# A change to a kernel

A Trainium2 kernel in raw Bass. Each change is traced through the code before it is run; then its result is given, and at the end why.

## The inputs

From the reference program:

~~~python
kernel_name = 'mk_lm_tower_d1_tok_ids256_r4_ae6283'
~~~

The reference program's inputs, by name, type and shape:

~~~text
x: int32 [2, 2048]
L0_tok_shared_embedding: float32 [12504, 64]
L0_tok_hash_weights_table: float32 [25000, 2]
L0_attn_Q: float32 [8, 64, 64]
L0_attn_E: float32 [8, 64, 64]
L0_ffn_ln1_w: float32 [64]
L0_ffn_ln2_w: float32 [64]
L0_ffn_wq: float32 [64, 64]
L0_ffn_wk: float32 [32, 64]
L0_ffn_wv: float32 [32, 64]
L0_ffn_wo: float32 [64, 64]
L0_ffn_router_w: float32 [8, 64]
L0_ffn_w1: float32 [8, 170, 64]
L0_ffn_w2: float32 [8, 64, 170]
L0_ffn_w3: float32 [8, 170, 64]
~~~

## The kernel

This version passes the check below. Parts that the changes do not touch are left out, as marked.

~~~python
from contextlib import ExitStack
import concourse.bass as bass
from concourse import mybir
F32 = mybir.dt.float32
BF16 = mybir.dt.bfloat16
I32 = mybir.dt.int32
U32 = mybir.dt.uint32
ALU = mybir.AluOpType
ACT = mybir.ActivationFunctionType
AX = mybir.AxisListType.X
P = 128
C = 64
NB, T = 2, 2048
BLK = 512
TPB = BLK // P
NBLK = NB * T // BLK
BPS = T // BLK
NT = NB * T // P
LH = 8
NPAIR = LH // 2
NH, NKV, HD = 4, 2, 16
VW = 32
NQK = (NH + NKV) * HD
NTERM = 6
KSC = NTERM * HD
KROWS = KSC + 3
QPART = [0, 0, 1, 1, 0, 2]
KPART = [0, 1, 0, 1, 2, 0]
NE, HID = 8, 170
EW = 32
NHID = NE * HID
NKT = (NHID + P - 1) // P
HASHP, HASHM, IC, NSPECIAL, VOCAB = 100003, 12500, 4, 4, 25000
HASH_A, HASH_B = (12345, 20011), (6789, 54321)
EPS_LN, EPS_RMS = 1e-5, 1e-6
NEG = -1e30
def at(n, k=1, per=1):
    return per * n + k + 1
def wait(eng, s, value):
    if not (isinstance(value, int) and value < 2):
        eng.wait_ge(s, value)
def bcast(ap, n):
    return ap.unsqueeze(len(ap.shape)).to_broadcast([*ap.shape, n])
def program(nc, ids, table, hash_w, lq, le, ln1, ln2, wqk, wrot, wv, wo, wr, w1, w3, w2, sel, cos, sin, out):
    with ExitStack() as ctx:
        def sb(name, shape, dt=F32):
            return ctx.enter_context(nc.sbuf_tensor(name, shape, dt))
        sems = []
        def sem(name, first=1):
            s = ctx.enter_context(nc.semaphore(name))
            if first:
                sems.append(s)
            return s
        ps = ctx.enter_context(nc.psum_tensor("ps", [P, 8, 512], F32))
        bank = [ps[:, i, :] for i in range(8)]
        parts_dram = nc.dram_tensor("qk_parts", (NBLK, NQK, 3, BLK), BF16, kind="Internal").ap()
# ... lines 57 to 63 left out
        Vn = sb("Vn", [P, NT, NKV * VW])
# ... lines 65 to 81 left out
        AB = sb("AB", [P, 2, BLK], BF16)
# ... lines 83 to 98 left out
        def weight3(name, n):
            return sb(name, [P, 3, n], BF16)
# ... lines 101 to 117 left out
        pexp = sb("pexp", [P, 2, NH, BLK])
# ... lines 119 to 130 left out
        WT = rp[:, :, :].bitcast(BF16).rearrange("p a (s t) -> p (a s) t", s=2)
# ... lines 132 to 139 left out
        rows_ok = sem("rows_ok")
        gathered = sem("gathered", first=0)
        emb_used = sem("emb_used")
        var_r = [sem(f"var_r{i}") for i in range(3)]
        xr_ok, x1_ok, split_ok, stacked, ab_ok = ([sem(f"{x}{i}") for i in range(2)] for x in ("xr_ok", "x1_ok", "split_ok", "stacked", "ab_ok"))
        sd_r = [sem(f"sd_r{i}") for i in range(3)]
        rr_ok, sum_ok = sem("rr_ok"), sem("sum_ok")
# ... lines 147 to 158 left out
        out_done = sem("out_done")
        qs_free = sem("qs_free")
        mx_ps, mx_ok, m3_ok, mt_ps, mrow_ok, m_in = sem("mx_ps"), sem("mx_ok"), sem("m3_ok"), sem("mt_ps"), sem("mrow_ok"), sem("m_in")
        st_ps, exp_ok, pv_ok = sem("st_ps"), sem("exp_ok"), sem("pv_ok")
        yT_ps, yT_ok, yn_ps, yn_ok = sem("yT_ps"), sem("yT_ok"), sem("yn_ps"), sem("yn_ok")
        xb_ok, xb1_ok, sb_ok, stb, abb_ok = sem("xb_ok"), sem("xb1_ok"), sem("sb_ok"), sem("stb"), sem("abb_ok")
        wo_ps, wo_ok = sem("wo_ps"), sem("wo_ok")
        var2_ok, sd2_ok = sem("var2_ok"), sem("sd2_ok")
        lg_ps, lg_ok, lm_ok, pe_ok, w_ok = sem("lg_ps"), sem("lg_ok"), sem("lm_ok"), sem("pe_ok"), sem("w_ok")
        WT_ps, WT_ok = sem("WT_ps"), sem("WT_ok")
        gu_ps, wb_ps, sg_ok, hu_ok, hh_ok, w2_done = sem("gu_ps"), sem("wb_ps"), sem("sg_ok"), sem("hu_ok"), sem("hh_ok"), sem("w2_done")
        eT_ok, en_ps, en_ok, fin_ok = sem("eT_ok"), sem("en_ps"), sem("en_ok"), sem("fin_ok")
        block = ctx.enter_context(nc.Block())
        outv = out.rearrange("b (t p) c -> p (b t) c", p=P)
        WEIGHTS = [(lq, lq3, NPAIR * P), (wqk, wqk3[:, :, 0:NQK], NQK), (wrot, wqk3[:, :, NQK:], NQK), (wv, wv3, NKV * HD),
                   (wo, wo3, C), (wr, wr3, NE), (w1, w13, NHID), (w3, w33, NHID)]
        WEIGHTS_A = 4
        STEPS = [(i, s) for i in range(NBLK) for s in range(TPB * (i % BPS + 1))]
        LAST = [max(g for g, (i, _) in enumerate(STEPS) if i == k) for k in range(NBLK)]
        UNITS = [(j, t, h, c) for j in range(NBLK) for t in range(TPB) for h in range(NH) for c in range(j % BPS + 1)]
        U_END = [sum(1 for u in UNITS if u[0] <= j) for j in range(NBLK)]
        def plan_units():
            due = [(LAST[j - 1] - 2, U_END[j]) for j in range(2, NBLK)]
            done, out = U_END[1], []
            for g in range(len(STEPS)):
                ahead = [-(-(u - done) // (d - g)) for d, u in due if d > g]
                n = max([0, *ahead])
                out.append((done, done + n))
                done += n
            return out
        IN_STEP = plan_units()
        EVENTS = [[] for _ in range(len(STEPS) + 8)]
        for j in range(2, NBLK):
            g = next(g for g, (_, u) in enumerate(IN_STEP) if u >= U_END[j])
            EVENTS[g + 1].append(("row", j))
        for i in range(NBLK):
            for d, e in enumerate(("norm", "y_copy", "y_stack", "y_product", "y_sum")):
                EVENTS[LAST[i] + 1 + d].append((e, i))
        ROOT = LAST[BPS - 1] + 6
        EVENTS[ROOT].append(("root", 0))
        EVENTS[ROOT + 1].append(("inverse", 0))
        for i, g in enumerate((2, 5, 10, 13)):
            for d, e in enumerate(("x_norm", "x_copy", "x_stack", "x_product", "x_keep")):
                EVENTS[ROOT + g + d].append((e, i))
        for d, e in ((20, "top_exp"), (21, "top_two")):
            EVENTS[ROOT + d].append((e, 0))
        for i in range(BPS):
            EVENTS[ROOT + 28 + i].append(("turn", i))
        EVENTS[-1] += [("root", 1), ("inverse", 1)]
        EVENTS_C = [[(e, i) for i in range(BPS + 2 * n, BPS + 2 * n + 2) for e in ("x_norm", "x_copy", "x_stack", "x_product", "x_keep")]
                    for n in range(2)]
        EVENTS_C.append([("top_exp", 1), ("top_two", 1)])
        EVENTS_C.append([("turn", i) for i in range(BPS, NBLK)])
        ROUND = {(e[0], i): r for r, (e, i) in enumerate([x for ev in (*EVENTS, *EVENTS_C) for x in ev if x[0] in ("y_copy", "x_copy")])}
        @block.sync
        def _(sp):
            for s in sems:
                sp.sem_inc(s, 1)
            sp.dma_start(xid[:, :], ids).then_inc(consts_in, 16)
            sp.dma_start(leS[:, :, :], le).then_inc(consts_in, 16)
            sp.dma_start(ln1b[:, :], ln1.to_broadcast([P, C])).then_inc(consts_in, 16)
            sp.dma_start(ln2b[:, :], ln2.to_broadcast([P, C])).then_inc(consts_in, 16)
            sp.dma_start(w2S[:, :, :], w2).then_inc(consts_in, 16)
            sp.dma_start(selb[:, :], sel).then_inc(consts_in, 16)
            def load_weights(first, last):
                for i in range(first, last):
                    src, _, n = WEIGHTS[i]
                    wait(sp, weight_free, at(i - 1))
                    sp.dma_start(wtmp[:, 0:n], src).then_inc(weight_in, 16)
            load_weights(0, WEIGHTS_A)
            with sp.Fori(0, NBLK) as n:
                sp.wait_ge(rope_ok, at(n, 0, 2))
                sp.dma_start(csb[:, 0, :], cos[:, bass.ts(n, BLK)]).then_inc(cs_in, 16)
                sp.dma_start(csb[:, 1, :], sin[:, bass.ts(n, BLK)]).then_inc(cs_in, 16)
                sp.wait_ge(parts_ok, at(n))
                sp.dma_start(parts_dram[bass.ts(n, 1), :, :, :].rearrange("a p s t -> (a p) s t"), qkp[:, :, :]).then_inc(parts_out, 16)
                sp.wait_ge(parts_out, at(n, 16, 16))
                for g in range(NTERM):
                    src = parts_dram[bass.ts(n, 1), 0:NH * HD, QPART[g], :].rearrange("a (h d) t -> d (a h) t", d=HD)
                    sp.dma_start(Qs[g * HD:(g + 1) * HD, bass.ts(n, 1), :, :].rearrange("p a h t -> p (a h) t"), src).then_inc(qk_in, 16)
                    src = parts_dram[bass.ts(n, 1), NH * HD:NQK, KPART[g], :].rearrange("a (h d) t -> d (a h) t", d=HD)
                    sp.dma_start(Ks[g * HD:(g + 1) * HD, bass.ts(n, 1), :, :].rearrange("p a h t -> p (a h) t"), src).then_inc(qk_in, 16)
            sp.wait_ge(qk_in, at(NBLK - 1, 12 * 16, 12 * 16))
            load_weights(WEIGHTS_A, len(WEIGHTS))
            with sp.Fori(0, NBLK) as n:
                sp.wait_ge(fin_ok, at(n))
                sp.dma_start(outv[:, bass.ts(n, TPB), :], fin[:, :, :]).then_inc(out_done, 16)
            sp.wait_ge(out_done, at(NBLK - 1, 16, 16))
        @block.gpsimd
        def _(pool):
            nc.gpsimd.memset(ident[:, :], 0.0)
            nc.gpsimd.memset(keep_t_ge_u[:, :], 1.0)
            nc.gpsimd.memset(Vn[:, :, :], 0.0)
            pool.drain()
            nc.gpsimd.memset(Ks[KSC:KROWS, :, :, :], 1.0)
# ... lines 254 to 273 left out
            def gather(n):
                wait(pool, emb_used, at(n, 0))
                for t in range(TPB):
                    for h in range(2):
                        pool.indirect_dma_start(emb[:, t, h, :], None, table,
                                                bass.IndirectOffsetOnAxis(ap=rows[:, n * TPB + t, h:h + 1], axis=0)).then_inc(gathered, 16)
                    pool.indirect_dma_start(embw[:, t, :], None, hash_w,
                                            bass.IndirectOffsetOnAxis(ap=rows[:, n * TPB + t, 2:3], axis=0)).then_inc(gathered, 16)
            def rotated(n):
                pool.wait_ge(rope_ok, at(n, 2, 2))
                wait(pool, parts_out, at(n, 0, 16))
                g.tensor_tensor(rp[:, 0, :], rp[:, 1, :], rp[:, 2, :], ALU.add)
                g.tensor_tensor(qkp[:, 0, :], rp[:, 1, :], rp[:, 2, :], ALU.add).then_inc(sum_ok, 1)
                pool.drain()
                g.tensor_tensor(rp[:, 3, :], rp[:, 0, :], qkp[:, 0, :], ALU.subtract)
                g.tensor_tensor(qkp[:, 1, :], rp[:, 0, :], qkp[:, 0, :], ALU.subtract)
                pool.drain()
                g.tensor_tensor(qkp[:, 2, :], rp[:, 3, :], qkp[:, 1, :], ALU.subtract).then_inc(parts_ok, 1)
# ... lines 292 to 313 left out
        def _(act):
            a = nc.scalar
            def split_copies(n, i, src):
                act.wait_ge(xr_ok[i], at(n))
                if i == 0:
                    wait(act, stacked[0], at(n - 1))
                    wait(act, stacked[1], at(n - 2))
                else:
                    if isinstance(n, int) and n == NBLK - 1:
                        act.wait_ge(stacked[1], at(n - 1))
                    else:
                        act.wait_ge(stacked[0], at(n + 1))
                a.activation(Sx[:, :, 0:C], src, ACT.Copy)
                a.activation(Sx[:, :, 2 * C:3 * C], src, ACT.Copy).then_inc(x1_ok[i], 1)
            def sqrt(n, i):
                act.wait_ge(var_r[i], at(n))
                a.activation(st[:, 2 + i, :], st[:, 2 + i, :], ACT.Sqrt).then_inc(sd_r[i], 1)
            def evac_ab(n, i):
                act.wait_ge(stacked[i], at(n))
                if i == 0:
                    wait(act, v_ps, at(n - 2))
                elif not (isinstance(n, int) and n == NBLK - 1):
                    act.wait_ge(qh_ps, at(n + 1, NPAIR, NPAIR))
                else:
                    act.wait_ge(v_ps, at(n - 1))
                a.activation(AB[:, :, :], bank[0].bitcast(BF16).rearrange("p (s t) -> p s t", s=2), ACT.Copy).then_inc(ab_ok[i], 1)
            def g_copy(n, c):
                act.wait_ge(g_ps, at(n, c + 1, TPB))
                a.activation(Gs[:, :, c * P:(c + 1) * P], bank[6 + c % 2].rearrange("p (a t) -> p a t", a=NPAIR),
                             ACT.Copy).then_inc(g_ok, 1)
            def v_copy(n):
                act.wait_ge(v_ps, at(n))
                act.wait_ge(v_ps, 1)
                a.activation(Vn[:, bass.ts(n, TPB), :].rearrange("p t (g w) -> p t g w", g=NKV)[:, :, :, 0:HD],
                             bank[1][:, 0:TPB * NKV * HD].rearrange("p (t g d) -> p t g d", t=TPB, g=NKV),
                             ACT.Copy).then_inc(v_ok, 1)
# ... lines 350 to 384 left out
            v_copy(NBLK - 1)
            def row(j):
                act.wait_ge(mt_ps, at(j))
                wait(act, m_in, at(j, 0, 48))
                a.activation(mrow[:, :], bank[6].bitcast(BF16)[0:3 * NH * TPB, 0:P], ACT.Copy).then_inc(mrow_ok, 1)
                act.wait_ge(mrow_ok, at(j))
                for g in range(3):
                    act.dma_start(Qs[KSC + g:KSC + g + 1, j, :, :].rearrange("p h (i t) -> p (h i) t", t=P),
                                  mrow[g * NH * TPB:(g + 1) * NH * TPB, :]).then_inc(m_in, 16)
            def norm(i):
                act.wait_ge(pv_ok, at(LAST[i]))
                wait(act, yn_ps, at(i - 1))
                a.activation(yT[:, :], bank[7], ACT.Copy).then_inc(yT_ok, 1)
            def first_split(r, src):
                wait(act, stb, at(r - 1))
                a.activation(Sx[:, :, 0:C], src, ACT.Copy)
                a.activation(Sx[:, :, 2 * C:3 * C], src, ACT.Copy).then_inc(xb1_ok, 1)
            def y_copy(i):
                act.wait_ge(yn_ok, at(i))
                first_split(ROUND["y", i], y_all[:, i * TPB:(i + 1) * TPB, :])
            def x_copy(i):
                act.wait_ge(xb_ok, at(i))
                first_split(ROUND["x", i], hn[:, :, :])
            def stack_copy(r, dst, misc):
                act.wait_ge(stb, at(r))
                a.activation(dst, bank[misc].bitcast(BF16).rearrange("p (s t) -> p s t", s=2), ACT.Copy).then_inc(abb_ok, 1)
            def y_stack(i):
                wait(act, wo_ps, at(i - 1))
                stack_copy(ROUND["y", i], AB[:, :, :], 6)
            def x_stack(i):
                stack_copy(ROUND["x", i], ABf[:, i, :, :], 6 if i < BPS else 7)
            def root(b):
                act.wait_ge(var2_ok, at(b))
                part = var2[:, b * (T // P):(b + 1) * (T // P)]
                a.activation(part, part, ACT.Sqrt).then_inc(sd2_ok, 1)
            def top_exp(b):
                act.wait_ge(lm_ok, at(b))
                part = slice(b * (T // P), (b + 1) * (T // P))
                a.activation(pr[:, part, :], lg[:, part, :], ACT.Exp).then_inc(pe_ok, 1)
            def turn(i):
                act.wait_ge(WT_ps, at(i))
                a.activation(WT[:, i, :], bank[6 if i < BPS else 7].bitcast(BF16)[0:3 * EW, 0:BLK], ACT.Copy).then_inc(WT_ok, 1)
            does = {"row": row, "norm": None, "y_copy": y_copy, "x_copy": x_copy, "y_stack": y_stack, "x_stack": x_stack,
                    "root": root, "top_exp": top_exp, "turn": turn}
            def events(found):
                for e, i in found:
                    if does.get(e):
                        does[e](i)
            row(0)
            row(1)
            act.wait_ge(parts_ok, at(NBLK - 1))
            for g, (i, s) in enumerate(STEPS):
                off = max(0, s - TPB * (i % BPS)) * P
                for hp in range(2):
                    act.wait_ge(st_ps, at(g, hp + 1, 2))
                    wait(act, pv_ok, at(g - 2))
                    a.activation(pexp[:, g % 2, 2 * hp:2 * hp + 2, off:], ps[:, 2 * hp:2 * hp + 2, off:], ACT.Exp,
                                 scale=float(HD) ** -0.5).then_inc(exp_ok, 1)
                events(EVENTS[g])
                if g == LAST[i]:
                    norm(i)
            for found in EVENTS[len(STEPS):]:
                events(found)
            def finish_copy(n):
                act.wait_ge(w2_done, at(n, NKT, NKT))
                wait(act, en_ps, at(n - 1))
                a.activation(yT[:, :], bank[6], ACT.Copy).then_inc(eT_ok, 1)
            def experts(n, q, found=()):
                for j in range(NKT):
                    m = min(P, NHID - j * P)
                    slot = (q + j) % 2
                    act.wait_ge(gu_ps, at(n, j + 1, NKT))
                    wait(act, hu_ok, at(n, j - 1, NKT))
                    a.activation(sg[0:m, slot, :], bank[slot][0:m, :], ACT.Silu).then_inc(sg_ok, 1)
                    if j == 0 and not (isinstance(n, int) and n == 0):
                        finish_copy(n - 1)
                    events(found[2 * j:2 * j + 2])
                events(found[2 * NKT:])
            experts(0, 0, EVENTS_C[0])
            experts(1, 1, EVENTS_C[1])
            experts(2, 0, EVENTS_C[2])
            experts(3, 1, EVENTS_C[3])
            with act.Fori(2, NBLK // 2) as p:
                experts(2 * p, 0)
# ... lines 469 to 471 left out
        def _(dve):
# ... lines 473 to 479 left out
            for s in range(1, NB + 1):
                v.memset(keep[:, s * BPS - 1:s * BPS], 0.0)
            dve.wait_ge(consts_in, at(0, 96, 16))
            v.tensor_scalar(dig[:, 0, :], xid[:, :], 63, None, ALU.bitwise_and)
            v.tensor_scalar(dig[:, 1, :], xid[:, :], 6, 63, ALU.logical_shift_right, ALU.bitwise_and)
            v.tensor_scalar(dig[:, 2, :], xid[:, :], 12, None, ALU.logical_shift_right)
            dve.drain()
            def reduce_mod(m):
# ... lines 488 to 535 left out
            def mean_square(n, i, x, eps):
                v.tensor_tensor(sq[:, :, :], x, x, ALU.mult)
                dve.drain()
                v.tensor_reduce(st[:, 1, :], sq[:, :, :], AX, ALU.add)
                dve.drain()
                v.tensor_scalar(st[:, 2 + i, :], st[:, 1, :], 1.0 / C, eps, ALU.mult, ALU.add).then_inc(var_r[i], 1)
            def inverse(n, i):
                dve.wait_ge(sd_r[i], at(n))
                v.reciprocal(st[:, 2 + i, :], st[:, 2 + i, :])
                dve.drain()
            def center(dst, x):
                v.tensor_reduce(st[:, 0, :], x, AX, ALU.add)
                dve.drain()
                v.tensor_scalar(st[:, 0, :], st[:, 0, :], -1.0 / C, None, ALU.mult)
                dve.drain()
                v.tensor_tensor(dst, x, bcast(st[:, 0, :], C), ALU.add)
                dve.drain()
            def split_rest(n, i, x):
                dve.wait_ge(x1_ok[i], at(n))
                v.tensor_tensor(res[:, :, :], x, Sx[:, :, 0:C], ALU.subtract)
                v.tensor_tensor(Sx[:, :, C:2 * C], x, Sx[:, :, 0:C], ALU.subtract)
                dve.drain()
                v.tensor_tensor(Sx[:, :, 3 * C:4 * C], res[:, :, :], Sx[:, :, C:2 * C], ALU.subtract).then_inc(split_ok[i], 1)
                dve.drain()
            def block_of(x, n):
                return x[:, bass.ds(n * TPB, TPB), :]
            def prep_embed(n):
                h0 = block_of(h_all, n)
                dve.wait_ge(gathered, 16 * 3 * TPB * (n + 1))
                v.tensor_tensor(t2[:, :, :, :], emb[:, :, :, :], bcast(embw[:, :, :], C), ALU.mult).then_inc(emb_used, 1)
                dve.drain()
                v.tensor_tensor(h0, t2[:, :, 0, :], t2[:, :, 1, :], ALU.add)
                dve.drain()
                center(xp, h0)
                mean_square(n, 0, xp, EPS_LN)
            def prep_norm(n):
                inverse(n, 0)
                v.tensor_tensor(rn[:, :, :], xp, bcast(st[:, 2, :], C), ALU.mult).then_inc(xr_ok[0], 1)
                dve.drain()
                split_rest(n, 0, rn[:, :, :])
            def post_add(n):
                h = block_of(h_all, n).rearrange("p (s m) d -> p m s d", s=2)
                dve.wait_ge(on_ps, at(n))
                v.tensor_tensor(h, h, bank[5][:, 0:2 * P].rearrange("p (m s d) -> p m s d", m=2, s=2), ALU.add).then_inc(on_ok, 1)
                dve.drain()
            def post_center(n):
                center(xc[:, :, :], block_of(h_all, n))
                mean_square(n, 1, xc[:, :, :], EPS_LN)
            def post_norm(n):
                inverse(n, 1)
                v.tensor_tensor(block_of(x_all, n), xc[:, :, :], bcast(st[:, 3, :], C), ALU.mult)
                dve.drain()
                mean_square(n, 2, block_of(x_all, n), EPS_RMS)
            def post_split(n):
                inverse(n, 2)
                v.tensor_tensor(xc[:, :, :], block_of(x_all, n), bcast(st[:, 4, :], C), ALU.mult)
                dve.drain()
                v.tensor_tensor(hn[:, :, :], xc[:, :, :], ln1b[:, :].unsqueeze(1).to_broadcast([P, TPB, C]), ALU.mult).then_inc(xr_ok[1], 1)
                dve.drain()
                split_rest(n, 1, hn[:, :, :])
            def post_rotate(n):
                dve.wait_ge(qk_ps, at(n))
                dve.wait_ge(cs_in, at(n, 32, 32))
                wait(dve, sum_ok, at(n, 0))
                v.tensor_tensor(rp[:, 1, :], bank[2][0:NQK, :], csb[:, 0, :], ALU.mult).then_inc(rope_ok, 1)
                v.tensor_tensor(rp[:, 2, :], bank[3][0:NQK, :], csb[:, 1, :], ALU.mult).then_inc(rope_ok, 1)
            def omega_mask(n, c):
                for e in range(2):
                    dve.wait_ge(om_ps, at(n, 2 * c + e + 1, 2 * TPB))
                    wait(dve, g_ps, at(n, c, TPB))
                    v.tensor_tensor(om[:, e, :, :], bank[4 + e].rearrange("p (a t) -> p a t", a=NPAIR),
                                    keep_t_ge_u[:, :].unsqueeze(1).to_broadcast([P, NPAIR, P]), ALU.mult).then_inc(om_ok, 1)
            def double_r(n):
                wait(dve, g_ps, at(n, 0, TPB))
                v.tensor_copy(rr[:, :, 0:C], rn[:, :, :]).then_inc(rr_ok, 1)
                v.tensor_copy(rr[:, :, C:2 * C], rn[:, :, :]).then_inc(rr_ok, 1)
# ... lines 612 to 656 left out
            post_norm(NBLK - 1)
            def maxima(first, last):
                for u in range(first, last):
                    j, t, h, c = UNITS[u]
                    k = j % BPS
                    w = BLK if c < k else (t + 1) * P
                    dve.wait_ge(mx_ps, at(u))
                    v.tensor_reduce(mxc[:, h, t, c:c + 1], bank[4 + u % 2][:, 0:w], AX, ALU.max).then_inc(mx_ok, 1)
                    if u + 1 < U_END[j]:
                        continue
                    dve.drain()
                    if k:
                        v.tensor_reduce(mneg[:, 0, :], mxc[:, :, :, 0:k + 1].rearrange("p h i c -> p (h i) c"), AX, ALU.max, negate=True)
                    else:
                        v.tensor_scalar(mneg[:, 0, :], mxc[:, :, :, 0].rearrange("p h i -> p (h i)"), -1.0, None, ALU.mult)
                    dve.drain()
                    wait(dve, mt_ps, at(j - 1))
                    v.tensor_copy(m3[:, 0, :], mneg[:, 0, :])
                    dve.drain()
                    v.tensor_tensor(mneg[:, 1, :], mneg[:, 0, :], m3[:, 0, :], ALU.subtract)
                    v.tensor_tensor(m3[:, 1, :], mneg[:, 0, :], m3[:, 0, :], ALU.subtract)
                    dve.drain()
                    v.tensor_tensor(m3[:, 2, :], mneg[:, 1, :], m3[:, 1, :], ALU.subtract).then_inc(m3_ok, 1)
                    dve.drain()
# ... lines 681 to 684 left out
            maxima(U_END[0], U_END[1])
            def norm(i):
                dve.wait_ge(yn_ps, at(i))
                yn = bank[6].rearrange("p (t h w) -> p t h w", t=TPB, h=NH)
                v.reciprocal(rden[:, :, :], yn[:, :, :, HD])
                dve.drain()
                v.tensor_tensor(y_all[:, i * TPB:(i + 1) * TPB, :].rearrange("p t (h d) -> p t h d", h=NH),
                                yn[:, :, :, 0:HD], bcast(rden[:, :, :], HD), ALU.mult).then_inc(yn_ok, 1)
                dve.drain()
            def later_splits(r, x):
                dve.wait_ge(xb1_ok, at(r))
                v.tensor_tensor(res[:, :, :], x, Sx[:, :, 0:C], ALU.subtract)
                v.tensor_tensor(Sx[:, :, C:2 * C], x, Sx[:, :, 0:C], ALU.subtract)
                dve.drain()
                v.tensor_tensor(Sx[:, :, 3 * C:4 * C], res[:, :, :], Sx[:, :, C:2 * C], ALU.subtract).then_inc(sb_ok, 1)
                dve.drain()
            def y_copy(i):
                later_splits(ROUND["y", i], y_all[:, i * TPB:(i + 1) * TPB, :])
            def x_copy(i):
                later_splits(ROUND["x", i], hn[:, :, :])
            def y_sum(i):
                x = x_all[:, i * TPB:(i + 1) * TPB, :]
                dve.wait_ge(wo_ps, at(i))
                v.tensor_tensor(x, x, bank[6][:, 0:TPB * C].rearrange("p (t c) -> p t c", t=TPB), ALU.add).then_inc(wo_ok, 1)
                dve.drain()
                v.tensor_tensor(sq[:, :, :], x, x, ALU.mult)
                dve.drain()
                v.tensor_reduce(var2[:, i * TPB:(i + 1) * TPB], sq[:, :, :], AX, ALU.add)
                dve.drain()
            def root(b):
                part = var2[:, b * (T // P):(b + 1) * (T // P)]
                v.tensor_scalar(part, part, 1.0 / C, EPS_RMS, ALU.mult, ALU.add).then_inc(var2_ok, 1)
            def inverse_root(b):
                part = var2[:, b * (T // P):(b + 1) * (T // P)]
                dve.wait_ge(sd2_ok, at(b))
                v.reciprocal(part, part)
                dve.drain()
            def x_norm(i):
                v.tensor_tensor(xc[:, :, :], x_all[:, i * TPB:(i + 1) * TPB, :], bcast(var2[:, i * TPB:(i + 1) * TPB], C), ALU.mult)
                dve.drain()
                v.tensor_tensor(hn[:, :, :], xc[:, :, :], ln2b[:, :].unsqueeze(1).to_broadcast([P, TPB, C]), ALU.mult).then_inc(xb_ok, 1)
                dve.drain()
            def x_keep(i):
                dve.wait_ge(lg_ps, at(i))
                v.tensor_copy(lg[:, i * TPB:(i + 1) * TPB, :],
                              bank[6 if i < BPS else 7][:, 0:TPB * NE].rearrange("p (t c) -> p t c", t=TPB)).then_inc(lg_ok, 1)
                dve.drain()
            def top_exp(b):
                part = slice(b * (T // P), (b + 1) * (T // P))
                v.tensor_reduce(cols[:, 0, part], lg[:, part, :], AX, ALU.max)
                dve.drain()
                v.tensor_tensor(lg[:, part, :], lg[:, part, :], bcast(cols[:, 0, part], NE), ALU.subtract).then_inc(lm_ok, 1)
                dve.drain()
            def top_two(b):
                part = slice(b * (T // P), (b + 1) * (T // P))
                rk = rank[:, :].unsqueeze(1).to_broadcast([P, T // P, NE])
# ... lines 741 to 748 left out
                for i in range(2):
                    v.tensor_reduce(c_[1 + i], p_, AX, ALU.max)
                    dve.drain()
                    v.tensor_tensor(t_, p_, bcast(c_[1 + i], NE), ALU.is_equal)
                    dve.drain()
                    v.tensor_tensor(t_, t_, rk, ALU.mult)
                    dve.drain()
                    v.tensor_reduce(c_[0], t_, AX, ALU.max)
                    dve.drain()
                    v.tensor_tensor(t_, t_, bcast(c_[0], NE), ALU.is_equal)
                    dve.drain()
                    if i == 0:
                        v.tensor_tensor(w_, t_, p_, ALU.mult)
                        dve.drain()
                        v.scalar_tensor_tensor(p_, t_, -2.0, p_, ALU.mult, ALU.add)
                        dve.drain()
                    else:
                        v.tensor_tensor(t_, t_, p_, ALU.mult)
                        dve.drain()
                        v.tensor_tensor(w_, t_, w_, ALU.add)
                        v.scalar_tensor_tensor(c_[0], c_[1], 1e-9, c_[2], ALU.add, ALU.add)
                        dve.drain()
                v.reciprocal(c_[3], c_[0])
                dve.drain()
                v.tensor_tensor(w_, w_, bcast(c_[3], NE), ALU.mult)
                dve.drain()
                v.tensor_copy(w3s[:, part, 0, 0:NE], w_)
                dve.drain()
                v.tensor_tensor(t_, w_, w3s[:, part, 0, 0:NE], ALU.subtract)
                v.tensor_tensor(w3s[:, part, 1, 0:NE], w_, w3s[:, part, 0, 0:NE], ALU.subtract)
                dve.drain()
                v.tensor_tensor(w3s[:, part, 2, 0:NE], t_, w3s[:, part, 1, 0:NE], ALU.subtract).then_inc(w_ok, 1)
                dve.drain()
            does = {"norm": norm, "y_copy": y_copy, "x_copy": x_copy, "y_sum": y_sum, "root": root, "inverse": inverse_root,
                    "x_norm": x_norm, "x_keep": x_keep, "top_exp": top_exp, "top_two": top_two}
            def events(found):
                for e, i in found:
                    if does.get(e):
                        does[e](i)
            for g in range(len(STEPS)):
                maxima(*IN_STEP[g])
                events(EVENTS[g])
            for found in EVENTS[len(STEPS):]:
                events(found)
            def finish(n):
                dve.wait_ge(en_ps, at(n))
                en = bank[7].rearrange("p (t s c) -> p t s c", t=TPB, s=2)
                v.tensor_tensor(xc[:, :, :], block_of(x_all, n), en[:, :, 0, :], ALU.add)
                dve.drain()
                v.tensor_tensor(sq[:, :, :], xc[:, :, :], en[:, :, 1, :], ALU.add).then_inc(en_ok, 1)
                dve.drain()
                wait(dve, out_done, at(n, 0, 16))
                v.tensor_tensor(fin[:, :, :], sq[:, :, :], block_of(h_all, n), ALU.add).then_inc(fin_ok, 1)
                dve.drain()
            def experts(n, q, found=()):
                for j in range(NKT):
                    m = min(P, NHID - j * P)
                    slot = (q + j) % 2
                    dve.wait_ge(sg_ok, at(n, j + 1, NKT))
                    v.tensor_tensor(hu[0:m, slot, :], sg[0:m, slot, :], bank[2 + slot][0:m, :], ALU.mult).then_inc(hu_ok, 1)
                    dve.drain()
                    dve.wait_ge(wb_ps, at(n, j + 1, NKT))
                    wait(dve, w2_done, at(n, j - 1, NKT))
                    v.tensor_tensor(hh[0:m, slot, :], hu[0:m, slot, :], bank[4 + slot][0:m, :], ALU.mult).then_inc(hh_ok, 1)
                    if j == 3 and not (isinstance(n, int) and n == 0):
                        finish(n - 1)
                    events(found[2 * j:2 * j + 2])
                events(found[2 * NKT:])
            experts(0, 0, EVENTS_C[0])
            experts(1, 1, EVENTS_C[1])
            experts(2, 0, EVENTS_C[2])
            experts(3, 1, EVENTS_C[3])
            with dve.Fori(2, NBLK // 2) as p:
                experts(2 * p, 0)
# ... lines 823 to 825 left out
        def _(pe):
            mm = nc.tensor.matmul
            def stack_transposes(n, i):
                pe.wait_ge(split_ok[i], at(n))
                if i == 0:
                    wait(pe, ab_ok[1], at(n - 2))
                elif isinstance(n, int) and n == NBLK - 1:
                    pe.wait_ge(ab_ok[1], at(n - 1))
                else:
                    pe.wait_ge(ab_ok[0], at(n + 1))
                dst = bank[0].bitcast(BF16).rearrange("p (s t) -> p s t", s=2)
                for t in range(TPB):
                    for s in range(2):
                        last = nc.tensor.transpose(dst[:, s, t * P:(t + 1) * P], Sx[:, t, s * P:(s + 1) * P], identb[:, :])
                last.then_inc(stacked[i], 1)
            def split3(dst, w, cols, x):
                for k in range(3):
                    last = mm(dst, w[:, k, cols], AB[:, k // 2, x], start=(k == 0), stop=(k == 2))
                return last
            def omega(n, c):
                for e, rT in enumerate((rTe, rTo)):
                    wait(pe, om_ok, at(n, 2 * (c - 1) + e + 1, 2 * TPB))
                    mm(bank[4 + e], rT[:, c * P:(c + 1) * P], qh[:, :, c * P:(c + 1) * P], start=True, stop=True).then_inc(om_ps, 1)
            def qk_products(n):
                pe.wait_ge(ab_ok[1], at(n))
                split3(bank[2][0:NQK, :], wqk3, slice(0, NQK), slice(0, BLK))
                split3(bank[3][0:NQK, :], wqk3, slice(NQK, 2 * NQK), slice(0, BLK)).then_inc(qk_ps, 1)
            def v_products(n):
                for t in range(TPB):
                    for k in range(3):
                        last = mm(bank[1][:, t * NKV * HD:(t + 1) * NKV * HD], AB[:, k // 2, t * P:(t + 1) * P], wv3[:, k, :],
                                  start=(k == 0), stop=(k == 2))
                last.then_inc(v_ps, 1)
            def main(n, post):
# ... lines 860 to 867 left out
                for p in range(NPAIR):
                    if p >= 2:
                        pe.wait_ge(qh_ok, at(n, p - 1, NPAIR))
                    split3(bank[2 + p % 2], lq3, slice(p * P, (p + 1) * P), slice(0, BLK)).then_inc(qh_ps, 1)
                pe.wait_ge(rT_ok, at(n))
                for c in range(TPB):
# ... lines 874 to 879 left out
                for c in range(TPB):
                    wait(pe, g_ok, at(n, c - 1, TPB))
                    mm(bank[6 + c % 2], Cd[:, c, :], qh[:, :, c * P:(c + 1) * P], start=True, stop=False).then_inc(inter_done, 1)
                    if c + 1 < TPB:
                        omega(n, c + 1)
# ... lines 885 to 909 left out
            with pe.Fori(1, NBLK) as n:
                main(n, True)
            def max_units(first, last):
                for u in range(first, last):
                    j, t, h, c = UNITS[u]
                    k = j % BPS
                    w = BLK if c < k else (t + 1) * P
                    pe.wait_ge(qk_in, at(j, 12 * 16, 12 * 16))
                    wait(pe, mx_ok, at(u - 2))
                    dst = bank[4 + u % 2]
                    last_mm = mm(dst[:, 0:w], Qs[0:KSC, j, h, t * P:(t + 1) * P], Ks[0:KSC, j - k + c, h // 2, 0:w], start=True, stop=(c < k))
                    if c == k:
                        last_mm = mm(dst[:, t * P:(t + 1) * P], identb[:, :], neg_t_lt_s[:, :], start=False, stop=True)
                    last_mm.then_inc(mx_ps, 1)
            reader = {}
            def take(b):
                if b in reader:
                    pe.wait_ge(*reader[b])
            def row(j):
                pe.wait_ge(m3_ok, at(j))
                take(6)
                nc.tensor.transpose(bank[6].bitcast(BF16)[0:3 * NH * TPB, 0:P], m3[:, :, :].rearrange("p g c -> p (g c)"),
                                    identb[:, :]).then_inc(mt_ps, 1)
                reader[6] = (mrow_ok, at(j))
            def score(g, hp):
                i, s = STEPS[g]
                d = s - TPB * (i % BPS)
                off = max(0, d) * P
                wait(pe, exp_ok, at(g - 1, hp + 1, 2))
                if s == 0 and hp == 0:
                    pe.wait_ge(m_in, at(i, 48, 48))
                for h in (2 * hp, 2 * hp + 1):
                    last = mm(ps[:, h, off:], Ks[:, i - i % BPS + s // TPB, hp, s % TPB * P:(s % TPB + 1) * P],
                              Qs[:, i, h, off:], start=True, stop=(d < 0))
                    if d >= 0:
                        last = mm(ps[:, h, off:off + P], identb[:, :], neg_s_gt_t[:, :], start=False, stop=True)
                last.then_inc(st_ps, 1)
            def weigh(g):
                i, s = STEPS[g]
                off = max(0, s - TPB * (i % BPS)) * P
                pe.wait_ge(exp_ok, at(g, 2, 2))
                if s == 0:
                    wait(pe, yT_ok, at(i - 1))
                for h in range(NH):
                    last = mm(bank[7][h * VW:(h + 1) * VW, off:], Vn[:, i // BPS * (T // P) + s, h // 2 * VW:(h // 2 + 1) * VW],
                              pexp[:, g % 2, h, off:], start=(s == 0), stop=(g == LAST[i]))
                last.then_inc(pv_ok, 1)
            def norm(i):
                pe.wait_ge(yT_ok, at(i))
                take(6)
                for t in range(TPB):
                    last = nc.tensor.transpose(bank[6][:, t * P:(t + 1) * P], yT[:, t * P:(t + 1) * P], ident[:, :])
                last.then_inc(yn_ps, 1)
                reader[6] = (yn_ok, at(i))
            def stack(r, b):
                pe.wait_ge(sb_ok, at(r))
                take(b)
                dst = bank[b].bitcast(BF16).rearrange("p (s t) -> p s t", s=2)
                for t in range(TPB):
                    for s in range(2):
                        last = nc.tensor.transpose(dst[:, s, t * P:(t + 1) * P], Sx[:, t, s * P:(s + 1) * P], identb[:, :])
                last.then_inc(stb, 1)
                reader[b] = (abb_ok, at(r))
            def y_stack(i):
                stack(ROUND["y", i], 6)
            def x_stack(i):
                stack(ROUND["x", i], 6 if i < BPS else 7)
            def y_product(i):
                pe.wait_ge(late_ok, at(0, 1))
                pe.wait_ge(abb_ok, at(ROUND["y", i]))
                take(6)
                for t in range(TPB):
                    for k in range(3):
                        last = mm(bank[6][:, t * C:(t + 1) * C], AB[:, k // 2, t * P:(t + 1) * P], wo3[:, k, :], start=(k == 0), stop=(k == 2))
                last.then_inc(wo_ps, 1)
                reader[6] = (wo_ok, at(i))
            def x_product(i):
                b = 6 if i < BPS else 7
                pe.wait_ge(late_ok, at(0, 2))
                pe.wait_ge(abb_ok, at(ROUND["x", i]))
                take(b)
                for t in range(TPB):
                    for k in range(3):
                        last = mm(bank[b][:, t * NE:(t + 1) * NE], ABf[:, i, k // 2, t * P:(t + 1) * P], wr3[:, k, :], start=(k == 0), stop=(k == 2))
                last.then_inc(lg_ps, 1)
                reader[b] = (lg_ok, at(i))
            def turn(i):
                b = 6 if i < BPS else 7
                pe.wait_ge(w_ok, at(i // BPS))
                take(b)
                for t in range(TPB):
                    last = nc.tensor.transpose(bank[b].bitcast(BF16)[0:3 * EW, t * P:(t + 1) * P],
                                               w3s[:, i * TPB + t, :, :].rearrange("p g e -> p (g e)"), identb[:, :])
                last.then_inc(WT_ps, 1)
                reader[b] = (WT_ok, at(i))
            does = {"row": row, "norm": norm, "y_stack": y_stack, "y_product": y_product, "x_stack": x_stack,
                    "x_product": x_product, "turn": turn}
            def events(found):
                for e, i in found:
                    if does.get(e):
                        does[e](i)
            pe.wait_ge(on_ok, at(NBLK - 1))
            max_units(0, U_END[0])
            stack_transposes(NBLK - 1, 1)
            row(0)
            qk_products(NBLK - 1)
            v_products(NBLK - 1)
            max_units(U_END[0], U_END[1])
            row(1)
            pe.wait_ge(rope_ok, at(NBLK - 1, 2, 2))
            pe.wait_ge(v_ok, at(NBLK - 1))
            for g in range(len(STEPS)):
                first, last = IN_STEP[g]
                half = (first + last) // 2
                score(g, 0)
                max_units(first, half)
                score(g, 1)
                if g:
                    weigh(g - 1)
                max_units(half, last)
                events(EVENTS[g])
            weigh(len(STEPS) - 1)
            for found in EVENTS[len(STEPS):]:
                events(found)
            pe.wait_ge(late_ok, at(0, 4))
            reader[7] = (yT_ok, at(NBLK - 1))
            pe.wait_ge(exp_ok, at(len(STEPS) - 1, 2, 2))
            pe.wait_ge(wo_ok, at(NBLK - 1))
            pe.wait_ge(WT_ok, at(BPS - 1))
            def gates(n, j, q):
                m = min(P, NHID - j * P)
                slot = (q + j) % 2
                wait(pe, hu_ok, at(n, j - 1, NKT))
                for dst, w in ((bank[slot], w13), (bank[2 + slot], w33)):
                    for i in range(3):
                        last = mm(dst[0:m, :], w[:, i, j * P:j * P + m], ABf[:, bass.ds(n, 1), i // 2, :].rearrange("p a t -> p (a t)"),
                                  start=(i == 0), stop=(i == 2))
                last.then_inc(gu_ps, 1)
                wait(pe, hh_ok, at(n, j - 1, NKT))
                mm(bank[4 + slot][0:m, :], selb[:, j * P:j * P + m], WT[:, bass.ds(n, 1), :].rearrange("p a t -> p (a t)"),
                   start=True, stop=True).then_inc(wb_ps, 1)
            def down(n, j, q):
                m = min(P, NHID - j * P)
                pe.wait_ge(hh_ok, at(n, j + 1, NKT))
                if j == 0:
                    wait(pe, eT_ok, at(n - 1))
                mm(bank[6][j % 2 * C:(j % 2 + 1) * C, :], w2S[0:m, j, :], hh[0:m, (q + j) % 2, :],
                   start=(j < 2), stop=(j >= NKT - 2)).then_inc(w2_done, 1)
            def finish(n):
                pe.wait_ge(eT_ok, at(n))
                if isinstance(n, int):
                    take(7)
                else:
                    pe.wait_ge(en_ok, at(n - 1))
                for t in range(TPB):
                    last = nc.tensor.transpose(bank[7][:, t * P:(t + 1) * P], yT[:, t * P:(t + 1) * P], ident[:, :])
                last.then_inc(en_ps, 1)
                reader[7] = (en_ok, at(n))
            def experts(n, q, found=()):
                for j in range(NKT):
                    gates(n, j, q)
                    if j:
                        down(n, j - 1, q)
                    elif not (isinstance(n, int) and n == 0):
                        down(n - 1, NKT - 1, 1 - q)
                    if j == 2 and not (isinstance(n, int) and n == 0):
                        finish(n - 1)
                    events(found[2 * j:2 * j + 2])
                events(found[2 * NKT:])
# ... lines 1079 to 1087 left out
def rope_tables():
    import numpy as np
    inv_freq = 1.0 / 10000.0 ** (np.arange(0, HD, 2, dtype=np.float32) / HD)
    freqs = np.outer(np.arange(T, dtype=np.float32), inv_freq)
    emb = np.concatenate([freqs, freqs], axis=-1)
    cos, sin = np.cos(emb).astype(np.float32), np.sin(emb).astype(np.float32)
    sin = np.concatenate([-sin[:, :HD // 2], sin[:, HD // 2:]], axis=-1)
    return [np.ascontiguousarray(np.tile(x.T, (NH + NKV, NB))) for x in (cos, sin)]
def kernel(x, L0_tok_shared_embedding, L0_tok_hash_weights_table, L0_attn_Q, L0_attn_E, L0_ffn_ln1_w, L0_ffn_ln2_w,
# ... lines 1097 to 1101 left out
    def twice(w):
        return np.concatenate([w, w], axis=0)
# ... lines 1104 to 1108 left out
    arrays = {
# ... lines 1110 to 1124 left out
        "sel": np.tile(np.arange(NKT * P)[None, :] // HID == np.arange(EW)[:, None], (3, 1)).astype(ml_dtypes.bfloat16),
# ... lines 1126 to 1130 left out
    args = [nc.dram_tensor(k, a.shape, mybir.dt.from_np(a.dtype), kind="ExternalInput").ap() for k, a in arrays.items()]
    out = nc.dram_tensor("out", (NB, T, C), F32, kind="ExternalOutput").ap()
# ... lines 1133 to 1136 left out
~~~

## The check

Each version is built for the chip and then run in the instruction-level simulator with its race detector on. The run must end, and the outputs must be finite and agree with the reference within bounds. A version can fail by a data race, a semaphore race, a deadlock, NaN or inf, wrong values, a read of memory that it has not written, or a refusal by the build. The simulator fills memory that was never written with NaN and refuses most reads of bytes that still belong to an earlier tile.

## Change 1, to the kernel above

~~~diff
--- before.py
+++ after.py
@@ -177,39 +177,48 @@
         LAST = [max(g for g, (i, _) in enumerate(STEPS) if i == k) for k in range(NBLK)]
         UNITS = [(j, t, h, c) for j in range(NBLK) for t in range(TPB) for h in range(NH) for c in range(j % BPS + 1)]
         U_END = [sum(1 for u in UNITS if u[0] <= j) for j in range(NBLK)]
+        def step_cost(g):
+            i, s = STEPS[g]
+            return (NH * 2 + 1) * (BLK - max(0, s - TPB * (i % BPS)) * P)
         def plan_units():
             due = [(LAST[j - 1] - 2, U_END[j]) for j in range(2, NBLK)]
             done, out = U_END[1], []
             for g in range(len(STEPS)):
-                ahead = [-(-(u - done) // (d - g)) for d, u in due if d > g]
-                n = max([0, *ahead])
+                ahead = [(u - done) * step_cost(g) / sum(map(step_cost, range(g, d))) for d, u in due if d > g]
+                n = int(max([0, *ahead]) + 0.999)
                 out.append((done, done + n))
                 done += n
             return out
         IN_STEP = plan_units()
-        EVENTS = [[] for _ in range(len(STEPS) + 8)]
+        FLUSH = 12
+        X_AT = (10, 13, 16, 19)
+        EVENTS = {e: [[] for _ in range(len(STEPS) + FLUSH)] for e in ("pe", "act", "dve")}
+        def put(chain, i, g):
+            for d, engine, name in chain:
+                EVENTS[engine][g + d].append((name, i))
+        Y_CHAIN = [(1, "act", "norm"), (2, "pe", "norm"), (3, "dve", "norm"), (3, "act", "y_copy"), (5, "dve", "y_copy"),
+                   (5, "pe", "y_stack"), (6, "act", "y_stack"), (7, "pe", "y_product"), (8, "dve", "y_sum")]
+        X_CHAIN = [(0, "dve", "x_norm"), (0, "act", "x_copy"), (2, "dve", "x_copy"), (2, "pe", "x_stack"), (3, "act", "x_stack"),
+                   (4, "pe", "x_product"), (5, "dve", "x_keep")]
         for j in range(2, NBLK):
             g = next(g for g, (_, u) in enumerate(IN_STEP) if u >= U_END[j])
-            EVENTS[g + 1].append(("row", j))
+            put([(0, "pe", "row"), (1, "act", "row")], j, g)
         for i in range(NBLK):
-            for d, e in enumerate(("norm", "y_copy", "y_stack", "y_product", "y_sum")):
-                EVENTS[LAST[i] + 1 + d].append((e, i))
-        ROOT = LAST[BPS - 1] + 6
-        EVENTS[ROOT].append(("root", 0))
-        EVENTS[ROOT + 1].append(("inverse", 0))
-        for i, g in enumerate((2, 5, 10, 13)):
-            for d, e in enumerate(("x_norm", "x_copy", "x_stack", "x_product", "x_keep")):
-                EVENTS[ROOT + g + d].append((e, i))
-        for d, e in ((20, "top_exp"), (21, "top_two")):
-            EVENTS[ROOT + d].append((e, 0))
+            put(Y_CHAIN, i, LAST[i])
+        ROOT = LAST[BPS - 1] + 8
+        ROOTS = [(0, "dve", "root"), (0, "act", "root"), (1, "dve", "inverse")]
+        put(ROOTS, 0, ROOT)
+        for i, g in enumerate(X_AT):
+            put(X_CHAIN, i, LAST[BPS - 1] + g)
+        put([(0, "dve", "top_exp"), (1, "act", "top_exp"), (2, "dve", "top_two")], 0, LAST[BPS - 1] + X_AT[-1] + 6)
         for i in range(BPS):
-            EVENTS[ROOT + 28 + i].append(("turn", i))
-        EVENTS[-1] += [("root", 1), ("inverse", 1)]
+            put([(0, "pe", "turn"), (1, "act", "turn")], i, LAST[BPS - 1] + X_AT[-1] + 10 + i)
+        put(ROOTS, 1, len(STEPS) + FLUSH - 2)
         EVENTS_C = [[(e, i) for i in range(BPS + 2 * n, BPS + 2 * n + 2) for e in ("x_norm", "x_copy", "x_stack", "x_product", "x_keep")]
                     for n in range(2)]
         EVENTS_C.append([("top_exp", 1), ("top_two", 1)])
         EVENTS_C.append([("turn", i) for i in range(BPS, NBLK)])
-        ROUND = {(e[0], i): r for r, (e, i) in enumerate([x for ev in (*EVENTS, *EVENTS_C) for x in ev if x[0] in ("y_copy", "x_copy")])}
+        ROUND = {(e[0], i): r for r, (e, i) in enumerate([x for ev in (*EVENTS["act"], *EVENTS_C) for x in ev if x[0] in ("y_copy", "x_copy")])}
         @block.sync
         def _(sp):
             for s in sems:
@@ -424,7 +433,7 @@
             def turn(i):
                 act.wait_ge(WT_ps, at(i))
                 a.activation(WT[:, i, :], bank[6 if i < BPS else 7].bitcast(BF16)[0:3 * EW, 0:BLK], ACT.Copy).then_inc(WT_ok, 1)
-            does = {"row": row, "norm": None, "y_copy": y_copy, "x_copy": x_copy, "y_stack": y_stack, "x_stack": x_stack,
+            does = {"row": row, "norm": norm, "y_copy": y_copy, "x_copy": x_copy, "y_stack": y_stack, "x_stack": x_stack,
                     "root": root, "top_exp": top_exp, "turn": turn}
             def events(found):
                 for e, i in found:
@@ -440,10 +449,8 @@
                     wait(act, pv_ok, at(g - 2))
                     a.activation(pexp[:, g % 2, 2 * hp:2 * hp + 2, off:], ps[:, 2 * hp:2 * hp + 2, off:], ACT.Exp,
                                  scale=float(HD) ** -0.5).then_inc(exp_ok, 1)
-                events(EVENTS[g])
-                if g == LAST[i]:
-                    norm(i)
-            for found in EVENTS[len(STEPS):]:
+                events(EVENTS["act"][g])
+            for found in EVENTS["act"][len(STEPS):]:
                 events(found)
             def finish_copy(n):
                 act.wait_ge(w2_done, at(n, NKT, NKT))
@@ -785,10 +792,12 @@
                 for e, i in found:
                     if does.get(e):
                         does[e](i)
-            for g in range(len(STEPS)):
-                maxima(*IN_STEP[g])
-                events(EVENTS[g])
-            for found in EVENTS[len(STEPS):]:
+            for g, (first, last) in enumerate(IN_STEP):
+                half = (first + last) // 2
+                maxima(first, half)
+                events(EVENTS["dve"][g])
+                maxima(half, last)
+            for found in EVENTS["dve"][len(STEPS):]:
                 events(found)
             def finish(n):
                 dve.wait_ge(en_ps, at(n))
@@ -944,16 +953,19 @@
                     if d >= 0:
                         last = mm(ps[:, h, off:off + P], identb[:, :], neg_s_gt_t[:, :], start=False, stop=True)
                 last.then_inc(st_ps, 1)
-            def weigh(g):
+            def weigh(g, part):
                 i, s = STEPS[g]
                 off = max(0, s - TPB * (i % BPS)) * P
-                pe.wait_ge(exp_ok, at(g, 2, 2))
-                if s == 0:
-                    wait(pe, yT_ok, at(i - 1))
-                for h in range(NH):
-                    last = mm(bank[7][h * VW:(h + 1) * VW, off:], Vn[:, i // BPS * (T // P) + s, h // 2 * VW:(h // 2 + 1) * VW],
-                              pexp[:, g % 2, h, off:], start=(s == 0), stop=(g == LAST[i]))
-                last.then_inc(pv_ok, 1)
+                lo, hi = max(off, part * (BLK // 2)), (part + 1) * (BLK // 2) if s else (1 - part) * BLK
+                if part == 0:
+                    pe.wait_ge(exp_ok, at(g, 2, 2))
+                    if s == 0:
+                        wait(pe, yT_ok, at(i - 1))
+                for h in range(NH if lo < hi else 0):
+                    last = mm(bank[7][h * VW:(h + 1) * VW, lo:hi], Vn[:, i // BPS * (T // P) + s, h // 2 * VW:(h // 2 + 1) * VW],
+                              pexp[:, g % 2, h, lo:hi], start=(s == 0), stop=(g == LAST[i]))
+                if part == (1 if s else 0):
+                    last.then_inc(pv_ok, 1)
             def norm(i):
                 pe.wait_ge(yT_ok, at(i))
                 take(6)
@@ -1020,16 +1032,21 @@
             pe.wait_ge(v_ok, at(NBLK - 1))
             for g in range(len(STEPS)):
                 first, last = IN_STEP[g]
-                half = (first + last) // 2
+                stand = [first + (last - first) * k // 4 for k in range(5)]
                 score(g, 0)
-                max_units(first, half)
+                max_units(stand[0], stand[1])
                 score(g, 1)
+                max_units(stand[1], stand[2])
                 if g:
-                    weigh(g - 1)
-                max_units(half, last)
-                events(EVENTS[g])
-            weigh(len(STEPS) - 1)
-            for found in EVENTS[len(STEPS):]:
+                    weigh(g - 1, 0)
+                max_units(stand[2], stand[3])
+                if g:
+                    weigh(g - 1, 1)
+                max_units(stand[3], stand[4])
+                events(EVENTS["pe"][g])
+            weigh(len(STEPS) - 1, 0)
+            weigh(len(STEPS) - 1, 1)
+            for found in EVENTS["pe"][len(STEPS):]:
                 events(found)
             pe.wait_ge(late_ok, at(0, 4))
             reader[7] = (yT_ok, at(NBLK - 1))
~~~

### Trace

1. The diff, hunk by hunk.
- Planning: `step_cost` weights `IN_STEP`. `EVENTS` becomes three lists (pe, act, dve) with `FLUSH = 12`. `Y_CHAIN`, `X_CHAIN`, `ROOT`, `X_AT` and the `turn` events get new steps, and `ROUND` is taken from the act list. This touches banks 6 and 7, Sx, AB, ABf, hn, stb, xb1_ok, sb_ok, abb_ok, yn_ok, wo_ok and lg_ok.
- act: `norm` becomes an event one step after LAST. It touches yT, bank 7, yT_ok.
- dve: `maxima` is split in halves around the events. It touches banks 4 and 5 and mx_ok.
- pe: `weigh(g, part)` splits columns of bank 7. It touches pexp and pv_ok.
- pe loop: `max_units` goes in quarters, with `weigh` parts between them.

2. `weigh`. For s = 0, off = 0: part 0 has lo, hi = 0, 512, and part 1 has 256, 0, so it issues nothing. `part == (1 if s else 0)` increments pv_ok in part 0. For s = 1 in block 0, off = 128: part 0 is 128:256 and part 1 is 256:512. For s = 3, off = 384: part 0 is empty (384, 256) and part 1 is 384:512. Does a part ever increment an undefined `last`? For s > 0 part 1 always has lo <= 384 < 512. There is one pv_ok increment per step. `start=True` occurs only at s = 0 and over all 512 columns, one quadrant per head, so no later part clears bits. The exp_ok wait is in part 0, which runs before part 1 even when empty. This closes.

3. act `norm` at LAST + 1. It waits `pv_ok` at(LAST[i]), which pe gives in its step LAST + 1 before its events. The next block's first `weigh` is in pe step LAST + 2 and waits `yT_ok` at(i - 1). act has already issued exp(LAST + 1) before its event, so pe's score(LAST + 2, 0) is served. yT is overwritten only after `wait(act, yn_ps, at(i - 1))`. No fault here.

4. The step numbers. Blocks have 4, 8, 12, 16, 4, 8, 12, 16 steps, so LAST = 3, 11, 23, 39, 43, 51, 63, 79.
- act y_copy (LAST + 3): 6, 14, 26, 42, 46, 54, 66, 82.
- act x_copy (39 + 10, 13, 16, 19): 49, 52, 55, 58.
- ROUND: y0..y4 = 0..4, x0 = 5, x1 = 6, y5 = 7, x2 = 8, x3 = 9, y6 = 10, y7 = 11.
- pe's stack events and dve's copy events sit at act's copy + 2, and act's stack events at copy + 3, for both chains, so the order of rounds agrees on all engines.

5. Chains 3 and 4 overlap now. pe order on bank 6: stack y3 at 44, norm 4 at 45, product y3 at 46, stack y4 at 48. Does product y3 overwrite norm 4's data? `take(6)` waits yn_ok of block 4. dve runs norm(4) in its step 46, after `maxima(first, half)`, whose products pe has issued in step 46 before its events. dve needs yn_ps from pe step 45. That is satisfiable. AB: act y_stack(4) at 49 waits `wo_ps` at(3), issued at 46. Fine.

6. Sx at rounds 7 and 8: y5's copy is act step 54, x2's is act step 55. `wait(act, stb, at(r - 1))` for x2 needs pe's y_stack(5), at pe step 51 + 5 = 56. Is act stuck for pe step 56? pe's score(56, ...) needs exp_ok of step 55, and act issues both exponentials of step 55 before its events. dve y_copy(5) at 56 needs only xb1_ok from act step 54. hn: dve x_norm(2) at 55 follows dve x_copy(1) at 54, which waited xb1_ok of x1, so act has read hn. pe can reach stack y5. This place closes, provided pe's bank 6 is free.

7. pe events in step 56. `put(Y_CHAIN, 5, 51)` places y_stack(5) at 51 + 5 = 56. `put(X_CHAIN, 1, 52)` places x_product(1) at 52 + 4 = 56. The Y loop runs first, so the list is y_stack(5), then x_product(1).
- `stack(7, 6)`: waits sb_ok, then `take(6)`, where the reader is (abb_ok, at(6)) from x_stack(1) in pe step 54. act does that copy in step 52 + 3 = 55, listed before x_copy(2). Served. Then `last.then_inc(stb, 1)` and `reader[b] = (abb_ok, at(r))` with r = 7.
- `x_product(1)`: b = 6. `late_ok` is a weight matter whose increments lie in part in unprinted lines. `pe.wait_ge(abb_ok, at(6))` is met. `take(6)` now waits abb_ok >= at(7) = 9.

8. Who gives abb_ok its value 9? It starts at 1 by `sp.sem_inc(s, 1)`, and each `stack_copy` adds 1. The act stack events are y0 at 9, y1 at 17, y2 at 29, y3 at 45, y4 at 49, x0 at 52, x1 at 55, y5 at 51 + 6 = 57. Through act step 56 that is seven, so abb_ok = 8. The eighth is in act step 57.

9. Can act reach its step 57 events while pe stands in step 56 events? In act step 57 the loop first does `act.wait_ge(st_ps, at(g, hp + 1, 2))` with g = 57, then the exponential, then `events(EVENTS["act"][g])`. st_ps for g = 57 comes from `score(57, 0)`, which pe issues only in its step 57, after the step 56 events. pe's wait is in its own instruction stream ahead of that score. The count of st_ps is one per half step, so after score(56, 1) it is 1 + 114 = 115, while act asks at(57, 1, 2) = 116. act waits for pe, and pe waits for act.

10. Does another increment or another engine break this circle? No other printed instruction increments abb_ok or st_ps, and dve increments neither. In the old order each engine's y_stack stood in the same numbered step, so act's copy followed exp(g), served by score(g). The new tables put act one step later, which needs a pe step free of a second bank 6 user. Step 56 is not.

11. Remaining places, briefly. `root` 0 is at 47 on dve behind y_sum(3) in the same list, which is correct. The split dve maxima keep `UNITS` in order, and the `mx_ps` waits of each half need only products that pe issues in that step. A `row` event in pe has the same one-step gap to act and the same exposure, depending on `IN_STEP`; it is not needed for the finding.

12. Forecast. The circle at pe step 56 is independent of timing: pe waits abb_ok 9 at `take(6)`, act waits st_ps 116. No race or wrong value was seen on the way there. The expected failure is a deadlock.

Verdict before the run: it deadlocks (chance of passing: 3 in 100).

### Result

The version deadlocked.

~~~text
DeadlockException: Deadlock detected!
simulate(): machine quiescent with 39 timeline(s) still parked — deadlock:
  core 0 I-2648: parked on SemWait { wait: SyncWait { sync_type: semaphore, id: 153, ant_name: Some("mx_ps"), wait_mode: sem_ge_imm, wait_value: Some(99), wait_reg: None }, receive_overhead_ns: 7 }
  core 0 I-4811: parked on SemWait { wait: SyncWait { sync_type: semaphore, id: 157, ant_name: Some("mrow_ok"), wait_mode: sem_ge_imm, wait_value: Some(4), wait_reg: None }, receive_overhead_ns: 29 }
[cut]
~~~

## Trying a fix

The cut message shows dve waiting for unit 97 (`mx_ps` 99) and `mrow_ok` 4, which is pe's `take(6)`. `IN_STEP[8]` ends at 97, past `U_END[2]` = 96, so `put` places pe's `row(2)` in step 8, before `y_stack(0)`. act's `row(2)` is in step 9, behind exponentials needing `score(9)`; pe issues that and unit 97 only after step 8. The one-step act delay sets this off. `row(4)` with `norm(2)` at 25, `row(7)` with `x_stack(3)` at 60, and steps 56 and 68 repeat it. Same-step act copies cure all of these without moving the bank's users. Separately, at 53 `x_product(0)` needs `yn_ok` from dve step 54, behind units pe issues in 54; `X_AT` must separate them.

~~~diff
--- before.py
+++ after.py
@@ -192,5 +192,5 @@
         IN_STEP = plan_units()
         FLUSH = 12
-        X_AT = (10, 13, 16, 19)
+        X_AT = (11, 14, 18, 21)
         EVENTS = {e: [[] for _ in range(len(STEPS) + FLUSH)] for e in ("pe", "act", "dve")}
         def put(chain, i, g):
@@ -198,10 +198,10 @@
                 EVENTS[engine][g + d].append((name, i))
         Y_CHAIN = [(1, "act", "norm"), (2, "pe", "norm"), (3, "dve", "norm"), (3, "act", "y_copy"), (5, "dve", "y_copy"),
-                   (5, "pe", "y_stack"), (6, "act", "y_stack"), (7, "pe", "y_product"), (8, "dve", "y_sum")]
-        X_CHAIN = [(0, "dve", "x_norm"), (0, "act", "x_copy"), (2, "dve", "x_copy"), (2, "pe", "x_stack"), (3, "act", "x_stack"),
+                   (5, "pe", "y_stack"), (5, "act", "y_stack"), (7, "pe", "y_product"), (8, "dve", "y_sum")]
+        X_CHAIN = [(0, "dve", "x_norm"), (0, "act", "x_copy"), (2, "dve", "x_copy"), (2, "pe", "x_stack"), (2, "act", "x_stack"),
                    (4, "pe", "x_product"), (5, "dve", "x_keep")]
         for j in range(2, NBLK):
             g = next(g for g, (_, u) in enumerate(IN_STEP) if u >= U_END[j])
-            put([(0, "pe", "row"), (1, "act", "row")], j, g)
+            put([(0, "pe", "row"), (0, "act", "row")], j, g)
         for i in range(NBLK):
             put(Y_CHAIN, i, LAST[i])
@@ -213,5 +213,5 @@
         put([(0, "dve", "top_exp"), (1, "act", "top_exp"), (2, "dve", "top_two")], 0, LAST[BPS - 1] + X_AT[-1] + 6)
         for i in range(BPS):
-            put([(0, "pe", "turn"), (1, "act", "turn")], i, LAST[BPS - 1] + X_AT[-1] + 10 + i)
+            put([(0, "pe", "turn"), (0, "act", "turn")], i, LAST[BPS - 1] + X_AT[-1] + 10 + i)
         put(ROOTS, 1, len(STEPS) + FLUSH - 2)
         EVENTS_C = [[(e, i) for i in range(BPS + 2 * n, BPS + 2 * n + 2) for e in ("x_norm", "x_copy", "x_stack", "x_product", "x_keep")]
~~~

Each act copy now follows exponentials that the same pe step has already served, so a second bank 6 user can wait for it. The new `X_AT` puts stacks at 52, 55, 59, 62 and products at 54, 57, 61, 64, clear of norms and y products. Step 70 still pairs `y_product(6)` with `turn(0)`, but all 320 units end at step 60, so dve is free to serve it. Rounds keep one order on every engine. The risk is a miscounted plan or a left-out dependency. Chance of passing: 85 in 100.

The patched version passed the check.

The run confirms that the five patched lines together end the deadlock; the patched version was not run on a chip. The patch cures the circular waits and gives up act's one-step delay for row, stack and turn copies, keeping separate engine lists, the cost-weighted plan and split `weigh`. It leaves `y_product(6)` before `turn(0)` in pe step 70, safe only while no units remain. The `X_AT` change for step 53 had no run of its own.

## Why change 1 failed

The deciding rule comes from the code: each engine runs its program in order, so a pe wait must not precede the pe work that the engine able to satisfy it needs first. In the original kernel pe and act handled each row, stack and turn event in the same numbered step, act after that step's exponential, whose scores pe had already issued. A chip would hang too: these semaphore waits cannot be satisfied.

The trace in hindsight. The trace reached deadlock at a wrong first place. Steps 7 to 10 found the right mechanism, but at pe step 56, which pe never reaches. Steps 8 and 9 count correctly, so that collision is a separate, later one, not run by itself. Step 6 is false in "pe can reach stack y5", since pe stops at step 8. In the patched version act's `y_stack`(5) stands in step 56 too, and `x_product`(1) has moved to step 57.

Step 11 is false in "it is not needed for the finding": the row exposure is the reported stop. It left `IN_STEP` uncomputed, though `step_cost` is printed. Step 12 is false in taking "The circle at pe step 56" as the stop; the true step is 8.

To carry over. When a schedule change moves the engine that frees a shared PSUM bank one step after the engine that fills it, list every user of that bank per step, planner-placed events included. For every step holding two users, earliest first, check whether the second user's wait precedes work that the freeing engine needs first.
